# A change to a kernel

A Trainium2 kernel in Tile for eight cores. Each change is traced through the code before it is run; then its result is given, and at the end why.

## The inputs

From the reference program:

~~~python
kernel_name = 'mk_adaln_ffn_d1_seqx_r8_f92179'
_drawn_inputs = setup_float32
def setup_float32(seed: int=0):
    np.random.seed(seed)
    _w = jnp.asarray
    def _rec_inputs():
        import jax
        import jax.numpy as jnp
        _rk = jax.random.key(0)
        x = 7.22e-05 + 1 * jax.random.normal(jax.random.fold_in(_rk, 1), (16, 128, 256), jnp.float32)
        _lenS = 128 - jax.random.randint(jax.random.fold_in(_rk, 7), (16,), 0, max(1, 128 // 4) + 1, jnp.int32)
        _lenS2 = 128 - jax.random.randint(jax.random.fold_in(_rk, 8), (16,), 0, max(1, 128 // 4) + 1, jnp.int32)
        cond_2048 = jax.random.bernoulli(jax.random.fold_in(_rk, 11), 0.5063, (16, 256)).astype(jnp.float32)
        return (x, cond_2048)
    x, cond_2048 = _rec_inputs()
    def _L0_cond_setup():
        import jax, jax.numpy as jnp
        import numpy as np
        NH = 8
        NEG = -1e+30
        key = jax.random.key(0)
        k1, k2, k3, k4 = jax.random.split(key, 4)
        B, D, T = (4, 128, 256)
        x = jax.random.normal(k1, (B, D, T), dtype=jnp.float32)
        mask = jax.random.randint(k2, (B, T), 0, 2).astype(jnp.float32)
        lim = float(np.sqrt(6.0 / (D + D)))
        Wq = jax.random.uniform(k3, (D, D), dtype=jnp.float32, minval=-lim, maxval=lim)
        Wo = jax.random.uniform(k4, (D, D), dtype=jnp.float32, minval=-lim, maxval=lim)
        return {'x': x, 'mask': mask, 'Wq': Wq, 'Wo': Wo}
    _L0_cond_all = _L0_cond_setup()
    _L0_cond_in = {k: v for k, v in _L0_cond_all.items() if k in ('Wq', 'Wo')}
    del _L0_cond_all
    def _L0_ffn_setup():
        import jax, jax.numpy as jnp
        import numpy as np
        B, S, H, I, E = (2, 256, 256, 176, 8)
        TOP_K = 2
        key = jax.random.key(0)
        k0, k1, k2, k3, k4 = jax.random.split(key, 5)
        scale = float(np.sqrt(2.0 / (H + I)))
        return {'hidden_states': jax.random.normal(k0, (B, S, H), dtype=jnp.float32), 'router_w': jax.random.normal(k1, (E, H), dtype=jnp.float32) * H ** (-0.5), 'gate_w': jax.random.normal(k2, (E, I, H), dtype=jnp.float32) * scale, 'up_w': jax.random.normal(k3, (E, I, H), dtype=jnp.float32) * scale, 'down_w': jax.random.normal(k4, (E, H, I), dtype=jnp.float32) * scale}
    _L0_ffn_all = _L0_ffn_setup()
    _L0_ffn_in = {k: v for k, v in _L0_ffn_all.items() if k in ('router_w', 'gate_w', 'up_w', 'down_w')}
    del _L0_ffn_all
    return {'x': x, 'cond_2048': cond_2048, 'L0_cond_Wq': _L0_cond_in['Wq'], 'L0_cond_Wo': _L0_cond_in['Wo'], 'L0_ffn_router_w': _L0_ffn_in['router_w'], 'L0_ffn_gate_w': _L0_ffn_in['gate_w'], 'L0_ffn_up_w': _L0_ffn_in['up_w'], 'L0_ffn_down_w': _L0_ffn_in['down_w']}
def setup_float32(seed=0):
    import zlib
    import numpy as np
    out = dict(_drawn_inputs(seed))
    spreads = {}
    factors = {}
    for name, (base, spread) in spreads.items():
        noise = np.random.default_rng([zlib.crc32(name.encode()), seed]).standard_normal(out[name].shape)
        drawn = base * np.exp(spread * noise) if base else spread * noise
        out[name] = jnp.asarray(drawn.astype(out[name].dtype))
    for name, factor in factors.items():
        out[name] = (out[name] * factor).astype(out[name].dtype)
    return out
def setup_inputs():
    return {k: jnp.asarray(v).astype(jnp.bfloat16) for k, v in setup_float32(0).items()}
~~~

## The kernel

This version passes the check below.

~~~python
import concourse.bass as bass
from concourse import mybir
from concourse.masks import make_identity
from concourse.replica_groups import get_cc_xor_peer_info
F32, BF16, U32 = mybir.dt.float32, mybir.dt.bfloat16, mybir.dt.uint32
ACTF = mybir.ActivationFunctionType
ALU = mybir.AluOpType
ET = mybir.EngineType
E, I, H, NH, DK = 8, 176, 256, 8, 16
SAFE = 4 * 75.0
NJ = E * I // 128
def input_shard_spec():
    c = ("core_a", "core_b", "hbm")
    return {"x": (c, None, None), "cond_2048": (c, None)}
def kernel(tc, ins, outs):
    nc = tc.nc
    x, mask = ins["x"], ins["cond_2048"]
    out = outs[0]
    with tc.tile_pool(name="sb", bufs=1) as sb, \
         tc.tile_pool(name="wk", bufs=4) as wk, \
         tc.tile_pool(name="pt", bufs=4) as ptp, \
         tc.tile_pool(name="ps", bufs=1, space=bass.MemoryType.PSUM) as ps, \
         nc.allow_low_precision("bf16 operands"), \
         tc.manual_schedule(engines={ET.PE, ET.Activation, ET.DVE, ET.SP, ET.Pool}):
        xs = sb.tile([128, 2, 256], BF16, name="xs")
        mbc = sb.tile([128, 2, 256], BF16, name="mbc")
        wq = sb.tile([128, 128], BF16, name="wq")
        wo = sb.tile([128, 128], BF16, name="wo")
        rw = sb.tile([E, 256], BF16, name="rw")
        gT = sb.tile([128, 2, E * I], BF16, name="gT")
        uT = sb.tile([128, 2, E * I], BF16, name="uT")
        wdr = sb.tile([128, E, 2, I], BF16, name="wdr")
        wd = sb.tile([128, 2, NJ, E, 16], BF16, name="wd")
        dT = sb.tile([128, NJ, 256], BF16, name="dT")
        ident = sb.tile([128, 128], BF16, name="ident")
        nc.sync.dma_start(out=wq[:], in_=ins["L0_cond_Wq"][:, :])
        nc.scalar.dma_start(out=xs[:, 0, :], in_=x[0, :, :])
        nc.sync.dma_start(out=mbc[:], in_=mask[:, :].partition_broadcast(128))
        nc.sync.dma_start(out=xs[:, 1, :], in_=x[1, :, :])
        nc.sync.dma_start(out=wo[:], in_=ins["L0_cond_Wo"][:, :])
        make_identity(nc, ident[:])
        nc.gpsimd.dma_start(out=rw[:], in_=ins["L0_ffn_router_w"][:, :])
        nc.gpsimd.dma_start(out=wdr[:], in_=ins["L0_ffn_down_w"][:, :, :].rearrange("e (p a) i -> p e a i", a=2))
        iota = sb.tile([128, E, 16], F32, name="iota")
        nc.gpsimd.iota(iota[:], [[1, E], [0, 16]], base=0, channel_multiplier=0, allow_small_or_imprecise_dtypes=True)
        for W, n in ((gT, "gate"), (uT, "up")):
            nc.sync.dma_start_transpose(out=W[:], in_=ins[f"L0_ffn_{n}_w"][:, :, :].rearrange("e i h -> (e i) h"))
        zz = sb.tile([128, 128], BF16, name="zz")
        wqp = sb.tile([128, NH, 32], BF16, name="wqp")
        c128 = sb.tile([128, NH], BF16, name="c128")
        onesb = sb.tile([128, NH], BF16, name="onesb")
        nc.vector.memset(zz[:], 0.0)
        nc.vector.memset(wqp[:], 0.0)
        nc.vector.memset(c128[:], 1.0 / 128)
        nc.vector.memset(onesb[:], 1.0)
        oh = [sb.tile([128, E, 16], BF16, name=f"oh{b}") for b in range(2)]
        for a in range(2):
            nc.gpsimd.tensor_copy(wd[:, a].rearrange("p j e i -> p e j i"), wdr[:, :, a, :].rearrange("p e (i j) -> p e j i", i=16))
        for a in range(2):
            nc.sync.dma_start_transpose(out=dT[:, :, a * 128:(a + 1) * 128], in_=wd[:, a].rearrange("p j e i -> p (j e i)"))
        def bank(k, dt=F32, banks=1):
            n = banks * (512 if dt == F32 else 1024)
            return ps.tile([128, n], dt, name=f"bk{k}_{n}", offset=2048 * k)
        warm = bank(5)
        def warmup(n):
            for _ in range(n):
                nc.tensor.matmul(warm[:, 0:128], lhsT=zz[:], rhs=zz[:], start=True, stop=True, skip_group_check=True)
        T = lambda name, shp, dt=BF16: [sb.tile(shp, dt, name=f"{name}{b}") for b in range(2)]
        xm, nm, nxm, XT, rm = (T(n, s) for n, s in (("xm", [128, 256]), ("nm", [128, 256]), ("nxm", [128, 256]), ("XT", [128, 2, 128]), ("rm", [128, 128])))
        VM, ndl, cx, cT, y = (T(n, s) for n, s in (("VM", [128, 2, NH, 17]), ("ndl", [128, NH]), ("cx", [128, 2, NH, 16]), ("cT", [128, 256]), ("y", [128, 256])))
        wfac = T("wfac", [128, 1], F32)
        qT = [T(f"qT{b}", [128, 256]) for b in range(2)]
        woT = sb.tile([128, 128], BF16, name="woT")
        rT = sb.tile([128, 2, E], BF16, name="rT")
        hgw = lambda g: wqp[:, g * 4:(g + 1) * 4, :].rearrange("p h d -> p (h d)")
        pqs, pvs, pcs, Ps = {}, {}, {}, {}
        def qmm(b, g):
            pqs[b, g] = bank({(0, 0): 7, (0, 1): 4, (1, 0): 7, (1, 1): 6}[b, g])
            nc.tensor.matmul(pqs[b, g][:, 0:256], lhsT=hgw(g), rhs=xs[:, b, :], start=True, stop=True)
        def qcp(b, g):
            nc.vector.tensor_tensor(out=qT[b][g][:], in0=pqs[b, g][:, 0:256], in1=mbc[:, b, :], op=ALU.mult)
        def xmul(b):
            nc.vector.tensor_tensor(out=xm[b][:], in0=xs[:, b, :], in1=mbc[:, b, :], op=ALU.mult)
        def vmm(b):
            pv = bank(6 + b)[:, 0:272].rearrange("p (k h c) -> p k h c", k=2, c=17)
            for k in range(2):
                ks = slice(k * 128, (k + 1) * 128)
                nc.tensor.matmul(pv[:, k, :, 0:16], lhsT=xm[b][:, ks], rhs=wqp[:, :, 0:16], start=True, stop=True, skip_group_check=True)
                nc.tensor.matmul(pv[:, k, :, 16], lhsT=mbc[:, b, ks], rhs=c128[:], start=True, stop=True, skip_group_check=True)
            pvs[b] = pv
        def vcp(b):
            nc.vector.tensor_copy(VM[b][:], pvs[b])
        def uniform(b):
            junk = wk.tile([128, 256], BF16, name="junk")
            nx = wk.tile([128, 1], F32, name="nx")
            nd = wk.tile([128, 1], F32, name="nd")
            nc.vector.scalar_tensor_tensor(out=junk[:], in0=mbc[:, b, :], scalar=1.0, in1=xs[:, b, :], op0=ALU.subtract, op1=ALU.mult, accum_out=nx[:])
            nc.vector.tensor_scalar(out=nm[b][:], in0=mbc[:, b, :], scalar1=1.0, scalar2=None, op0=ALU.subtract, op1=ALU.add, accum_out=nd[:])
            nc.vector.tensor_scalar(out=nxm[b][:], in0=nm[b][:], scalar1=nx[:, 0:1], scalar2=None, op0=ALU.mult)
            nc.vector.tensor_scalar(out=ndl[b][:], in0=onesb[:], scalar1=nd[:, 0:1], scalar2=1.0 / 128, op0=ALU.mult, op1=ALU.mult)
        def smm(b, h2):
            g, hl = h2 // 2, (h2 % 2) * 2
            pS = bank(2 * (h2 % 2), banks=2)
            for k in range(2):
                for d in range(2):
                    r = 32 * (hl + d)
                    nc.tensor.matmul(pS[:, d * 512 + k * 256:d * 512 + (k + 1) * 256], lhsT=qT[b][g][r:r + 32, k * 128:(k + 1) * 128],
                                     rhs=qT[b][g][r:r + 32, :], start=True, stop=True)
            Ps[b, h2] = pS
        def ex(b, h2, split=False):
            P = ptp.tile([128, 2, 2, 256], BF16, name="P")
            s = Ps[b, h2][:].rearrange("p (d k q) -> p d k q", d=2, k=2)
            if split:
                for k in range(2):
                    nc.scalar.activation(P[:, :, k, :], s[:, :, k, :], ACTF.Exp, scale=0.25)
            else:
                nc.scalar.activation(P[:], s, ACTF.Exp, scale=0.25)
            Ps[b, h2] = P
        def ctx(b, h2):
            if h2 == 0:
                pcs[b] = bank(4)[:].rearrange("p (a f) -> p a f", a=2)[:, :, 0:136].rearrange("p a (h c) -> p a h c", c=17)
            for d in range(2):
                h = h2 * 2 + d
                for qt in range(2):
                    for k in range(2):
                        nc.tensor.matmul(pcs[b][:, qt, h, :], lhsT=Ps[b, h2][:, d, k, qt * 128:(qt + 1) * 128], rhs=VM[b][:, k, h, :],
                                         start=(h == 0 and qt == 0 and k == 0), stop=False, skip_group_check=True)
        bad = sb.tile([128, 2], BF16, name="bad")
        flag = sb.tile([1, 1], mybir.dt.int32, name="flag")
        sqn = sb.tile([128, 2, 2 * NH], F32, name="sqn")
        def norms(b):
            sq = wk.tile([128, 2 * NH, 16], BF16, name="sq")
            v = VM[b][:, :, :, 0:16].rearrange("p k h c -> p (k h) c")
            nc.vector.tensor_tensor(out=sq[:], in0=v, in1=v, op=ALU.mult)
            nc.vector.tensor_reduce(out=sqn[:, b, :], in_=sq[:], axis=mybir.AxisListType.X, op=ALU.add)
        def check():
            ok = wk.tile([128, 4 * NH], F32, name="ok")
            nc.vector.tensor_scalar(out=ok[:], in0=sqn[:].rearrange("p b n -> p (b n)"), scalar1=SAFE, scalar2=None, op0=ALU.is_le, op1=ALU.add, accum_out=bad[:, 0:1])
            pf = bank(7)
            nc.tensor.matmul(pf[0:1, 0:1], lhsT=bad[:, 0:1], rhs=onesb[:, 0:1], start=True, stop=True)
            nc.vector.tensor_copy(flag[:], pf[0:1, 0:1])
        def exact():
            big = wk.tile([128, 256], BF16, name="big")
            vu = wk.tile([128, 2, 128], BF16, name="vu")
            nmx = wk.tile([128, 2], F32, name="nmx")
            den = wk.tile([128, 2], F32, name="den")
            qh = wk.tile([32, 256], BF16, name="qh")
            rdn = wk.tile([128, 2, 1], F32, name="rdn")
            cxs = wk.tile([128, 2, 128], BF16, name="cxs")
            P = wk.tile([128, 2, 256], BF16, name="Pe")
            PT = wk.tile([128, 4, 128], BF16, name="PTe")
            for b in range(2):
                nc.vector.tensor_scalar(out=big[:], in0=mbc[:, b, :], scalar1=1.0, scalar2=4.0e30 / 128, op0=ALU.subtract, op1=ALU.mult)
                pv = bank(7)
                for k in range(2):
                    nc.tensor.matmul(pv[:, k * 128:(k + 1) * 128], lhsT=xs[:, b, k * 128:(k + 1) * 128], rhs=wqp[:, :, 0:16], start=(k == 0), stop=(k == 1), skip_group_check=True)
                nc.vector.tensor_copy(vu[:].rearrange("p k f -> p (k f)"), pv[:, 0:256])
                with tc.For_i(0, NH, 1) as h:
                    pq = bank(6)
                    nc.tensor.matmul(pq[0:32, 0:256], lhsT=wqp[:, bass.ds(h, 1), :].rearrange("p o c -> p (o c)"), rhs=xs[:, b, :], start=True, stop=True)
                    nc.vector.tensor_tensor(out=qh[:], in0=pq[0:32, 0:256], in1=mbc[0:32, b, :], op=ALU.mult)
                    pS = bank(2)
                    for qt in range(2):
                        qs = slice(qt * 128, (qt + 1) * 128)
                        nc.tensor.matmul(pS[:, qt * 256:(qt + 1) * 256], lhsT=mbc[:, b, qs], rhs=big[:], start=(qt == 0), stop=False, skip_group_check=True)
                        nc.tensor.matmul(pS[:, qt * 256:(qt + 1) * 256], lhsT=qh[:, qs], rhs=qh[:], start=False, stop=(qt == 1), skip_group_check=True)
                    s = pS[:].rearrange("p (a k) -> p a k", a=2)
                    nc.vector.tensor_reduce(out=nmx[:], in_=s, axis=mybir.AxisListType.X, op=ALU.max, negate=True)
                    nc.vector.tensor_scalar(out=nmx[:], in0=nmx[:], scalar1=0.25, scalar2=None, op0=ALU.mult)
                    for qt in range(2):
                        nc.scalar.activation(P[:, qt, :], s[:, qt, :], ACTF.Exp, scale=0.25, bias=nmx[:, qt:qt + 1], accum_out=den[:, qt:qt + 1])
                    pT = bank(3, BF16)
                    for n in range(4):
                        nc.tensor.transpose(pT[:, n * 128:(n + 1) * 128], P[:, n // 2, (n % 2) * 128:(n % 2 + 1) * 128], ident[:])
                    nc.vector.tensor_copy(PT[:].rearrange("p n q -> p (n q)"), pT[:, 0:512])
                    pc = bank(7)
                    for n in range(4):
                        nc.tensor.matmul(pc[:, (n // 2) * 16:(n // 2 + 1) * 16], lhsT=PT[:, n, :], rhs=vu[:, n % 2, bass.ds(h * 16, 16)], start=(n % 2 == 0), stop=(n % 2 == 1), skip_group_check=True)
                    nc.vector.reciprocal(rdn[:, :, 0], den[:])
                    nc.vector.tensor_tensor(out=cxs[:, :, bass.ds(h * 16, 16)], in0=pc[:, 0:32].rearrange("p (a c) -> p a c", a=2), in1=rdn[:].to_broadcast([128, 2, 16]), op=ALU.mult)
                if b == 0:
                    for qt in range(2):
                        nc.tensor.matmul(pcs[0][:, qt, :, 0:16], lhsT=ident[:], rhs=cxs[:, qt].rearrange("p (h c) -> p h c", c=16), start=(qt == 0), stop=False, skip_group_check=True)
                        nc.tensor.matmul(pcs[0][:, qt, :, 16], lhsT=ident[:], rhs=onesb[:], start=False, stop=(qt == 1), skip_group_check=True)
                else:
                    pT = bank(3, BF16)
                    for qt in range(2):
                        nc.tensor.transpose(pT[:, qt * 128:(qt + 1) * 128], cxs[:, qt], ident[:])
                    nc.vector.tensor_copy(nxm[1][:], pT[:, 0:256])
                    nc.vector.tensor_copy(wq1[:].rearrange("p h c -> p (h c)"), ident[:])
                    nc.vector.memset(nm[1][:], 1.0)
                    nc.vector.memset(ndl[1][:], 1.0 / 128)
                    nc.vector.memset(VM[1][:], 0.0)
                    nc.vector.memset(Ps[1, 0][:], 0.0)
                    for g in range(2):
                        nc.vector.memset(qT[1][g][:], 0.0)
        wq1 = sb.tile([128, NH, 16], BF16, name="wq1")
        def init(b):
            for qt in range(2):
                qs = slice(qt * 128, (qt + 1) * 128)
                nc.tensor.matmul(pcs[b][:, qt, :, 0:16], lhsT=nxm[b][:, qs], rhs=wq1[:] if b else wqp[:, :, 0:16], start=False, stop=False, skip_group_check=True)
                nc.tensor.matmul(pcs[b][:, qt, :, 16], lhsT=nm[b][:, qs], rhs=ndl[b][:], start=False, stop=False, skip_group_check=True)
        rcs = {}
        def recip(b):
            rcs[b] = wk.tile([128, 2, NH, 1], F32, name="rc")
            nc.vector.reciprocal(rcs[b][:], pcs[b][:, :, :, 16:17])
        def norm(b):
            nc.vector.tensor_tensor(out=cx[b][:], in0=pcs[b][:, :, :, 0:16], in1=rcs[b][:].to_broadcast([128, 2, NH, 16]), op=ALU.mult)
        pr, v8s, pms, pTs = {}, {}, {}, {}
        M = T("M", [128, E])
        def rproj(b):
            pm = bank(3 if b else 6)[:, 0:8]
            for qt in range(2):
                nc.tensor.matmul(pm, lhsT=cx[b][:, qt].rearrange("p h c -> p (h c)"), rhs=rT[:, qt, :], start=(qt == 0), stop=(qt == 1))
            pms[b] = pm
        def rmcopy(b):
            nc.vector.tensor_copy(M[b][:], pms[b])
        def ctrans(b):
            pT = bank(4 if b else 7, BF16)
            for qt in range(2):
                nc.tensor.transpose(pT[:, qt * 128:(qt + 1) * 128], cx[b][:, qt].rearrange("p h c -> p (h c)"), ident[:])
            pTs[b] = pT
        def ctcopy(b):
            nc.vector.tensor_copy(cT[b][:], pTs[b][:, 0:256])
        def rlog(b):
            pr[b] = bank(3 if b else 5)[:, 0:8]
            nc.tensor.matmul(pr[b], lhsT=woT[:], rhs=M[b][:], start=True, stop=True)
            v8s[b] = wk.tile([128, 8], F32, name="v8")
        def rmax(b):
            nc.vector.max(out=v8s[b][:], in_=pr[b])
        def rarg(b):
            i8 = wk.tile([128, 8], U32, name="i8")
            nc.vector.max_index(out=i8[:], in_max=v8s[b][:], in_values=pr[b])
            i8s[b] = i8
        def onehot(b):
            nc.vector.scalar_tensor_tensor(out=oh[b][:].rearrange("p e o -> p (e o)"), in0=iota[:].rearrange("p e o -> p (e o)"), scalar=i8s[b][:, 0:1], in1=wfac[b][:, 0:1].to_broadcast([128, 128]), op0=ALU.is_equal, op1=ALU.mult)
        def oproj(b):
            pXs[b] = bank(4 if b else 6)[:, 0:256]
            for tt in range(2):
                nc.tensor.matmul(pXs[b][:, tt * 128:(tt + 1) * 128], lhsT=cT[b][:, tt * 128:(tt + 1) * 128], rhs=woT[:], start=True, stop=True, skip_group_check=True)
        def ocopy(b):
            o = XT[b][:].rearrange("p a e -> p (a e)")
            if b:
                nc.scalar.copy(o, pXs[b])
            else:
                nc.vector.tensor_copy(o, pXs[b])
        def rmask(b):
            pOs[b] = bank(3 if b else 5, BF16)
            nc.tensor.transpose(pOs[b][:, 0:128], oh[b][:].rearrange("p e o -> p (e o)"), ident[:])
        def mcopy(b):
            nc.vector.tensor_copy(rm[b][:], pOs[b][:, 0:128])
        pXs, pOs, dzs, i8s = {}, {}, {}, {}
        def gap(b):
            dzs[b] = wk.tile([128, 1], F32, name="dz")
            nc.vector.tensor_tensor(out=dzs[b][:], in0=v8s[b][:, 0:1], in1=v8s[b][:, 1:2], op=ALU.subtract)
        ths = {}
        def tweight(b):
            ths[b] = wk.tile([128, 1], F32, name="th")
            nc.scalar.activation(ths[b][:], dzs[b][:], ACTF.Tanh, scale=0.5)
        def weight(b):
            nc.vector.tensor_scalar(out=wfac[b][:], in0=ths[b][:], scalar1=1.0, scalar2=0.5, op0=ALU.add, op1=ALU.mult)
        CH = [list(range(j, min(j + 2, NJ))) for j in range(0, NJ, 2)]
        gus, acts, pys = {}, {}, {}
        def gu(b, c):
            kg, ku = (((7, 7), (6, 6), (0, 0), (1, 1), (2, 2), (7, 7)), ((6, 6), (0, 0), (1, 1), (2, 2), (3, 0), (7, 1)))[b][c]
            if kg == ku:
                t = bank(kg)
                gus[b, c] = [t[:, s * 256:(s + 1) * 256].rearrange("p (n t) -> p n t", t=128) for s in range(2)]
            else:
                gus[b, c] = [bank(k)[:, 0:256].rearrange("p (n t) -> p n t", t=128) for k in (kg, ku)]
            for d, j in enumerate(CH[c]):
                for tt in range(2):
                    for s, W in ((0, gT), (1, uT)):
                        nc.tensor.matmul(gus[b, c][s][:, d, :], lhsT=W[:, tt].rearrange("p (n j) -> p j n", j=NJ)[:, j, :], rhs=XT[b][:, tt, :],
                                         start=(d == 0 and tt == 0 and (s == 0 or kg != ku)), stop=(s == 1 and tt == 1), skip_group_check=True)
        ts, ums = {}, {}
        def silu(b, c):
            n = len(CH[c])
            ts[b, c] = wk.tile([128, 2, 128], BF16, name="t")
            nc.scalar.activation(ts[b, c][:, 0:n], gus[b, c][0][:, 0:n], ACTF.Silu)
        def tanh(b, c):
            n = len(CH[c])
            ts[b, c] = wk.tile([128, 2, 128], BF16, name="t")
            nc.scalar.activation(ts[b, c][:, 0:n], gus[b, c][0][:, 0:n], ACTF.Tanh, scale=0.5)
        def half(b, c):
            n = len(CH[c])
            s = wk.tile([128, 2, 128], BF16, name="s")
            nc.vector.scalar_tensor_tensor(out=s[:, 0:n], in0=ts[b, c][:, 0:n], scalar=1.0, in1=gus[b, c][0][:, 0:n], op0=ALU.add, op1=ALU.mult)
            ts[b, c] = s
        def um(b, c, f=1.0):
            n = len(CH[c])
            ums[b, c] = wk.tile([128, 2, 128], BF16, name="um")
            m = rm[b][:].rearrange("p (o t) -> p o t", o=1).to_broadcast([128, n, 128])
            if f == 1.0:
                nc.vector.tensor_tensor(out=ums[b, c][:, 0:n], in0=gus[b, c][1][:, 0:n], in1=m, op=ALU.mult)
            else:
                nc.vector.scalar_tensor_tensor(out=ums[b, c][:, 0:n], in0=gus[b, c][1][:, 0:n], scalar=f, in1=m, op0=ALU.mult, op1=ALU.mult)
        def mul(b, c, eng=None):
            n = len(CH[c])
            a = acts[b, c] = wk.tile([128, 2, 128], BF16, name="a")
            (eng or nc.vector).tensor_tensor(out=a[:, 0:n], in0=ts[b, c][:, 0:n], in1=ums[b, c][:, 0:n], op=ALU.mult)
        def resid(b):
            xv = xs[:, b, :].rearrange("p (q a) -> p a q", a=2)
            pys[b] = [bank(k) for k in ((4, 6) if b else (5,))]
            for q, t in enumerate(pys[b]):
                for a in range(2):
                    w = 128 // len(pys[b])
                    nc.tensor.matmul(t[:, a * w:(a + 1) * w], lhsT=ident[:], rhs=xv[:, a, q * w:(q + 1) * w], start=(a == 0), stop=False, skip_group_check=True)
        def down(b, c):
            for d, j in enumerate(CH[c]):
                for q, t in enumerate(pys[b]):
                    w = 128 // len(pys[b])
                    nc.tensor.matmul(t[:, 0:2 * w], lhsT=acts[b, c][:, d, :], rhs=dT[:, j, :].rearrange("p (a q) -> p a q", a=2)[:, :, q * w:(q + 1) * w],
                                     start=False, stop=(j == NJ - 1), skip_group_check=True)
        def fin(b):
            for q, t in enumerate(pys[b]):
                w = 128 // len(pys[b])
                yv = y[b][:].rearrange("p (q a) -> p a q", a=2)[:, :, q * w:(q + 1) * w]
                pv = t[:, 0:2 * w].rearrange("p (a q) -> p a q", a=2)
                if b and q == 0:
                    nc.vector.tensor_copy(yv, pv)
                else:
                    nc.scalar.copy(yv, pv)
        warmup(18)
        pw = bank(6, BF16)
        nc.tensor.transpose(pw[:, 0:128], wq[:], ident[:])
        nc.vector.tensor_copy(wqp[:, :, 0:16], pw[:, 0:128].rearrange("p (h d) -> p h d", h=NH))
        nc.gpsimd.tensor_copy(wq1[:], wqp[:, :, 0:16])
        warmup(5)
        qmm(0, 0)
        qmm(0, 1)
        warmup(4)
        qcp(0, 0)
        xmul(0)
        smm(0, 0)
        ex(0, 0, True)
        qcp(0, 1)
        vmm(0)
        smm(0, 1)
        ex(0, 1)
        vcp(0)
        xmul(1)
        qmm(1, 0)
        qcp(1, 0)
        vmm(1)
        vcp(1)
        smm(0, 2)
        ex(0, 2)
        qmm(1, 1)
        norms(0)
        norms(1)
        qcp(1, 1)
        check()
        ctx(0, 0)
        smm(0, 3)
        ex(0, 3)
        uniform(0)
        ctx(0, 1)
        init(0)
        pw = bank(6, BF16)
        nc.tensor.transpose(pw[:, 0:128], wo[:], ident[:])
        for tt in range(2):
            nc.tensor.transpose(pw[:, 128 + tt * 8:136 + tt * 8], rw[:, tt * 128:(tt + 1) * 128], ident[0:E, 0:E])
        nc.vector.tensor_copy(woT[:], pw[:, 0:128])
        nc.vector.tensor_copy(rT[:], pw[:, 128:144].rearrange("p (g e) -> p g e", g=2))
        smm(1, 0)
        ex(1, 0)
        ctx(0, 2)
        warmup(6)
        ctx(0, 3)
        _, (fv,) = nc.values_load_multi_w_load_instructions(flag[0:1, 0:1], engines=[ET.PE, ET.Activation, ET.DVE, ET.Pool, ET.SP], min_val=0, max_val=4096, skip_runtime_bounds_check_because="a count of at most 4096")
        with tc.If(fv < 128 * 4 * NH, preferred_fallthrough_block=False):
            exact()
        recip(0)
        norm(0)
        smm(1, 1)
        ex(1, 1)
        uniform(1)
        warmup(4)
        smm(1, 2)
        ex(1, 2)
        rproj(0)
        ctrans(0)
        rmcopy(0)
        ctcopy(0)
        ctx(1, 0)
        init(1)
        rlog(0)
        rmax(0)
        gap(0)
        tweight(0)
        oproj(0)
        ocopy(0)
        rarg(0)
        weight(0)
        onehot(0)
        smm(1, 3)
        ex(1, 3)
        ctx(1, 1)
        gu(0, 0)
        tanh(0, 0)
        rmask(0)
        mcopy(0)
        gu(0, 1)
        tanh(0, 1)
        ctx(1, 2)
        ctx(1, 3)
        um(0, 0, 0.5)
        recip(1)
        gu(0, 2)
        silu(0, 2)
        norm(1)
        half(0, 0)
        mul(0, 0, nc.gpsimd)
        gu(0, 3)
        um(0, 1, 0.5)
        rproj(1)
        ctrans(1)
        rmcopy(1)
        ctcopy(1)
        half(0, 1)
        mul(0, 1, nc.gpsimd)
        gu(0, 4)
        silu(0, 3)
        rlog(1)
        oproj(1)
        ocopy(1)
        rmax(1)
        um(0, 2)
        mul(0, 2, nc.gpsimd)
        gap(1)
        rarg(1)
        tweight(1)
        weight(1)
        silu(0, 4)
        gu(0, 5)
        silu(0, 5)
        um(0, 3)
        mul(0, 3, nc.gpsimd)
        resid(0)
        down(0, 0)
        onehot(1)
        um(0, 4)
        mul(0, 4, nc.gpsimd)
        gu(1, 0)
        um(0, 5)
        mul(0, 5, nc.gpsimd)
        down(0, 1)
        rmask(1)
        mcopy(1)
        silu(1, 0)
        recv = [sb.tile([128, 8, 256], BF16, name=f"recv{b}") for b in range(2)]
        ov = out[:, :, :].rearrange("(r b) p t -> b p r t", r=8)
        GR = ((1, 6), (6, 8))
        def send(b):
            for arm in tc.SwitchCoreId([ET.Pool, ET.SP], n=128):
                r = arm.logical % 8
                if r:
                    info = get_cc_xor_peer_info(arm.logical, r, node_id_4=arm.node_id_4)
                    slot = cc.sems[2 * b + (r >= GR[1][0])]
                    for hs in (slice(0, 128), slice(128, 256)):
                        cc.remote_dma(recv[b][:, r, hs], y[b][:, hs], remote_sem=slot, pid=info.peer_pid, routing_id=info.peer_routing_id,
                                      dma_engine_mask=info.peer_dma_mask)
                else:
                    cnt = [2 * sum(bin(get_cc_xor_peer_info(arm.logical + q, q, node_id_4=arm.node_id_4).peer_dma_mask).count("1") for q in range(*g)) for g in GR]
                    if b == 0:
                        cc.wait_entry_barrier(synchronizes=[recv[0][:], recv[1][:]])
                    nc.sync.dma_start(out=ov[b, :, 0], in_=y[b][:])
                    for g in range(2):
                        rs = slice(*GR[g])
                        cc.wait_inc(cc.sems[2 * b + g], cnt[g], acquire=[recv[b][:, rs]])
                        nc.sync.dma_start(out=ov[b, :, rs], in_=recv[b][:, rs])
        with tc.collective(replica_groups=[list(range(8))], shared_outs=[recv[0][:], recv[1][:]], sems=4) as cc:
            um(1, 0)
            mul(1, 0)
            gu(1, 1)
            silu(1, 1)
            um(1, 1)
            down(0, 2)
            gu(1, 2)
            silu(1, 2)
            mul(1, 1)
            um(1, 2)
            mul(1, 2, nc.gpsimd)
            down(0, 3)
            down(0, 4)
            gu(1, 3)
            down(0, 5)
            silu(1, 3)
            fin(0)
            send(0)
            um(1, 3)
            gu(1, 4)
            silu(1, 4)
            um(1, 4)
            mul(1, 3)
            resid(1)
            down(1, 0)
            gu(1, 5)
            silu(1, 5)
            mul(1, 4)
            um(1, 5)
            mul(1, 5)
            down(1, 1)
            down(1, 2)
            down(1, 3)
            down(1, 4)
            down(1, 5)
            fin(1)
            send(1)
~~~

## The check

Each version is built for the chip and then run in the instruction-level simulator with its race detector on. The run must end, and the outputs must be finite and agree with the reference within bounds. A version can fail by a data race, a semaphore race, a deadlock, NaN or inf, wrong values, a read of memory that it has not written, or a refusal by the build. The simulator fills memory that was never written with NaN and refuses most reads of bytes that still belong to an earlier tile. Tile gives a tile its slot at its first write; tiles of one tag take their slots in the order in which the code first writes them, while other ready work may be reordered; a deadlock over slots is found when the kernel is built.

## Change 1, to the kernel above

~~~diff
--- before.py
+++ after.py
@@ -47,6 +47,10 @@
             nc.sync.dma_start_transpose(out=W[:], in_=ins[f"L0_ffn_{n}_w"][:, :, :].rearrange("e i h -> (e i) h"))
         zz = sb.tile([128, 128], BF16, name="zz")
         wqp = sb.tile([128, NH, 32], BF16, name="wqp")
+        hsel = sb.tile([128, 4], BF16, name="hsel")
+        nc.vector.memset(hsel[:], 0.0)
+        for n in range(4):
+            nc.vector.memset(hsel[n * 32:(n + 1) * 32, n:n + 1], 1.0)
         c128 = sb.tile([128, NH], BF16, name="c128")
         onesb = sb.tile([128, NH], BF16, name="onesb")
         nc.vector.memset(zz[:], 0.0)
@@ -98,9 +102,9 @@
             nc.vector.tensor_scalar(out=nm[b][:], in0=mbc[:, b, :], scalar1=1.0, scalar2=None, op0=ALU.subtract, op1=ALU.add, accum_out=nd[:])
             nc.vector.tensor_scalar(out=nxm[b][:], in0=nm[b][:], scalar1=nx[:, 0:1], scalar2=None, op0=ALU.mult)
             nc.vector.tensor_scalar(out=ndl[b][:], in0=onesb[:], scalar1=nd[:, 0:1], scalar2=1.0 / 128, op0=ALU.mult, op1=ALU.mult)
-        def smm(b, h2):
+        def smm(b, h2, pS=None):
             g, hl = h2 // 2, (h2 % 2) * 2
-            pS = bank(2 * (h2 % 2), banks=2)
+            pS = pS or bank(2 * (h2 % 2), banks=2)
             for k in range(2):
                 for d in range(2):
                     r = 32 * (hl + d)
@@ -127,16 +131,23 @@
                                          start=(h == 0 and qt == 0 and k == 0), stop=False, skip_group_check=True)
         bad = sb.tile([128, 2], BF16, name="bad")
         flag = sb.tile([1, 1], mybir.dt.int32, name="flag")
-        sqn = sb.tile([128, 2, 2 * NH], F32, name="sqn")
-        def norms(b):
-            sq = wk.tile([128, 2 * NH, 16], BF16, name="sq")
-            v = VM[b][:, :, :, 0:16].rearrange("p k h c -> p (k h) c")
-            nc.vector.tensor_tensor(out=sq[:], in0=v, in1=v, op=ALU.mult)
-            nc.vector.tensor_reduce(out=sqn[:, b, :], in_=sq[:], axis=mybir.AxisListType.X, op=ALU.add)
-        def check():
+        sqT = [[sb.tile([128, 256], BF16, name=f"sqT{b}{g}") for g in range(2)] for b in range(2)]
+        def square(b, g, eng):
+            eng.tensor_tensor(out=sqT[b][g][:], in0=qT[b][g][:], in1=qT[b][g][:], op=ALU.mult)
+        def norms():
+            pns[0] = bank(6)
+            n = 0
+            for b in range(2):
+                for g in range(2):
+                    for k in range(2):
+                        nc.tensor.matmul(pns[0][:, n:n + 4], lhsT=sqT[b][g][:, k * 128:(k + 1) * 128], rhs=hsel[:], start=(n == 0), stop=(n == 28), skip_group_check=True)
+                        n += 4
+        pns = {}
+        def compare():
             ok = wk.tile([128, 4 * NH], F32, name="ok")
-            nc.vector.tensor_scalar(out=ok[:], in0=sqn[:].rearrange("p b n -> p (b n)"), scalar1=SAFE, scalar2=None, op0=ALU.is_le, op1=ALU.add, accum_out=bad[:, 0:1])
-            pf = bank(7)
+            nc.vector.tensor_scalar(out=ok[:], in0=pns[0][:, 0:32], scalar1=SAFE, scalar2=None, op0=ALU.is_le, op1=ALU.add, accum_out=bad[:, 0:1])
+        def count():
+            pf = bank(6)
             nc.tensor.matmul(pf[0:1, 0:1], lhsT=bad[:, 0:1], rhs=onesb[:, 0:1], start=True, stop=True)
             nc.vector.tensor_copy(flag[:], pf[0:1, 0:1])
         def exact():
@@ -194,6 +205,7 @@
                     nc.vector.memset(Ps[1, 0][:], 0.0)
                     for g in range(2):
                         nc.vector.memset(qT[1][g][:], 0.0)
+                    smm(1, 1, Ps[1, 1])
         wq1 = sb.tile([128, NH, 16], BF16, name="wq1")
         def init(b):
             for qt in range(2):
@@ -336,44 +348,50 @@
         ex(0, 0, True)
         qcp(0, 1)
         vmm(0)
+        square(0, 0, nc.gpsimd)
+        square(0, 1, nc.gpsimd)
         smm(0, 1)
         ex(0, 1)
         vcp(0)
         xmul(1)
         qmm(1, 0)
         qcp(1, 0)
-        vmm(1)
-        vcp(1)
+        qmm(1, 1)
+        qcp(1, 1)
+        warmup(1)
         smm(0, 2)
         ex(0, 2)
-        qmm(1, 1)
-        norms(0)
-        norms(1)
-        qcp(1, 1)
-        check()
+        square(1, 0, nc.vector)
+        square(1, 1, nc.vector)
         ctx(0, 0)
+        warmup(3)
+        norms()
+        vmm(1)
         smm(0, 3)
         ex(0, 3)
         uniform(0)
+        compare()
+        vcp(1)
         ctx(0, 1)
+        count()
         init(0)
         pw = bank(6, BF16)
         nc.tensor.transpose(pw[:, 0:128], wo[:], ident[:])
         for tt in range(2):
             nc.tensor.transpose(pw[:, 128 + tt * 8:136 + tt * 8], rw[:, tt * 128:(tt + 1) * 128], ident[0:E, 0:E])
-        nc.vector.tensor_copy(woT[:], pw[:, 0:128])
-        nc.vector.tensor_copy(rT[:], pw[:, 128:144].rearrange("p (g e) -> p g e", g=2))
         smm(1, 0)
         ex(1, 0)
         ctx(0, 2)
-        warmup(6)
+        smm(1, 1)
+        warmup(4)
         ctx(0, 3)
         _, (fv,) = nc.values_load_multi_w_load_instructions(flag[0:1, 0:1], engines=[ET.PE, ET.Activation, ET.DVE, ET.Pool, ET.SP], min_val=0, max_val=4096, skip_runtime_bounds_check_because="a count of at most 4096")
         with tc.If(fv < 128 * 4 * NH, preferred_fallthrough_block=False):
             exact()
         recip(0)
         norm(0)
-        smm(1, 1)
+        nc.vector.tensor_copy(woT[:], pw[:, 0:128])
+        nc.vector.tensor_copy(rT[:], pw[:, 128:144].rearrange("p (g e) -> p g e", g=2))
         ex(1, 1)
         uniform(1)
         warmup(4)
~~~

### Trace

1. Hunks in order.
 - New `hsel` [128,4] BF16, filled by five DVE memsets.
 - `smm` takes an optional `pS`; without it, `bank(2 * (h2 % 2), banks=2)` as before.
 - `sqn`, the old `norms` and `check` go. New: four `sqT` tiles [128,256], `square`, a PE-based `norms` on bank 6, `compare`, and `count` on bank 6 (was 7).
 - `exact` gains `smm(1, 1, Ps[1, 1])` for b == 1.
 - The schedule changes: `qmm(1,1)`/`qcp(1,1)` earlier, `vmm(1)`/`vcp(1)` later, `smm(1,1)` before the `If`, and the copies into `woT` and `rT` after the `If`.

2. `hsel`. `memset(hsel[:], 0.0)` writes all 512 elements; then n = 0..3 writes 1.0 at partitions 0-31, 32-63, 64-95 and 96-127 of column n. Start partitions are quadrant starts and everything is on DVE, with Tile adding the write-after-write waits. The result is a block selector, fully written before `norms` reads it.

3. Are the squares legal and written? `square(0, 0, nc.gpsimd)` and `square(0, 1, nc.gpsimd)` use SBUF only, which suits GpSimd. `qT[0][0]` and `qT[0][1]` come from `qcp(0,0)` and `qcp(0,1)`, both earlier. `square(1, g, nc.vector)` follows `qcp(1,0)` and `qcp(1,1)`. All four `sqT` tiles are written before `norms()`.

4. New count. For (b,g,k) = (0,0,0), n = 0: lhsT is `sqT[0][0][:,0:128]`, rhs [128,4], out columns 0:4, start True. A middle trip (1,0,0) has n = 16 and columns 16:20. The last, (1,1,1), has n = 28 and columns 28:32, stop True. The first matmul clears the written-bits over bank 6 on all four quadrants; the later columns are disjoint and find clear bits, so they overwrite, as the Trainium skill's PSUM page gives for groups sharing a bank. Columns 0:32 are all written. Rows 16-31 of each 32-row head are zero because `wqp` is padded with zeros, so each column is a head's squared norm.

5. Does the total still meet `128 * 4 * NH` = 4096? `compare` reads [128,32] and its add-accumulate gives at most 32, exact in BF16. 128 × 32 = 4096, so the constant agrees. Typical norms: Wq variance is about 0.153²/3 = 0.0078, times 128 inputs gives 1 per element and 16 per head, far below 300. The branch is not expected to be taken.

6. Bank 6 before the `If`: the first `pw` (read by the copy into `wqp`), `vmm(0)` (read by `vcp(0)`), `qmm(1,1)` (read by `qcp(1,1)`), `norms` (read by `compare`), `pf` (read by the flag copy), then `pw` again. Each reader is written before the next occupant. On PE the count matmul waits for DVE's `compare`, which waits for `norms`, earlier on PE. No cycle. Bank 7: `qmm(0,0)`, read by `qcp(0,0)`, `qmm(1,0)`, read by `qcp(1,0)`, then `vmm(1)`, read by `vcp(1)`; closed.

7. `VM[1]` is now written by `vcp(1)` after `compare`; its first reader is `ctx(1,0)`, long after. `VM[0]` is written before `ctx(0,0)`. The tag `P` has four slots: `ex(0,0..3)` fill them, `ex(1,0)` reuses the slot freed by `ctx(0,0)`, `ex(1,1)` that of `ctx(0,1)`. Both are issued earlier.

8. `smm(1,1)` takes banks 2 and 3. Their former holder is `smm(0,3)`, read by `ex(0,3)` earlier. So the normal path gets its slot. Its tile is `Ps[1,1]`, and its reader `ex(1,1)` now stands after the `If`. It is therefore live across `exact()`.

9. What does `exact` take? In the head loop: `pq = bank(6)`, `pS = bank(2)`, `pT = bank(3, BF16)`, `pc = bank(7)`; before the loop `pv = bank(7)`; in the b == 1 arm `pT = bank(3, BF16)` again. Bank 2 is bytes 4096-6143 and bank 3 is 6144-8191: exactly the bytes of the live `Ps[1,1]`. Before the change `smm(1,1)` came after the `If`, so nothing held them there.

10. Does the recompute `smm(1, 1, Ps[1, 1])` settle it? On values yes: `qT[1]` is zeroed first and the matmuls refill both banks with zeros. On slot life it makes matters worse: it is another access to the old tile after `pS` and `pT` have been placed over it. A tile's release depends on all its accessors, so `Ps[1,1]` is released only after `ex(1,1)`.

11. Follow the slot in program order under `manual_schedule`. The first write of `pS` in `exact` is a PE matmul and needs banks 2 free, hence `Ps[1,1]` released. The release needs `smm(1,1,Ps[1,1])`, later on PE in the same block, and `ex(1,1)` on ACT after the block. PE would wait for an instruction behind itself: a cycle, independent of `fv`, since slots are assigned when the kernel is built.

12. The same for `pw`. `nc.tensor.transpose(pw[:, 0:128], wo[:], ident[:])` writes bank 6 before the `If`; `nc.vector.tensor_copy(woT[:], pw[:, 0:128])` and the `rT` copy now read after `norm(0)`, after the `If`. In `exact` the first `pq` matmul needs bank 6 while `pw` is held. Its release is behind DVE instructions after the block, and DVE inside the block must read `pq` first. This is a second cycle, met earlier in program order than the bank 2 one, with no recompute. Were the bytes shared freely, a taken branch would give wrong `woT` and `rT`.

13. Could explicit `offset=2048 * k` exempt these tiles from liveness? The printed lines do not show how an offset tile is checked. In the earlier version no two live tiles shared a bank, so it gives no instance of overlap. If offsets only produced byte-level dependencies, the build would pass, and with the branch untaken the outputs would be right.

14. After the `If`: `woT`, `rT` are written before `rproj(0)`, `rlog(0)`, `oproj(0)`; `rproj(0)` takes bank 6 after both copies. `warmup` stays on bank 5, whose next user is `rlog(0)`. Nothing wrong there.

15. Weighing: the normal path's numbers and banks are sound. The fault is live PSUM tiles, `pw` first and `Ps[1,1]` second, across a block that allocates the same banks; by the slot rule both are waits that never end, certain on every schedule and expected when the kernel is built. The uncertainty is the treatment of offset tiles. The forecast is a deadlock over slots.

Verdict before the run: it deadlocks (chance of passing: 36 in 100).

### Result

The version deadlocked.

~~~text
concourse.bass_interp.DeadlockException: Deadlock detected!
Tile bk6_512_398 (needed by I-371, BassTileConditionalBlock from kernel.py::389) is waiting for a slot of tag 'offset=12288 bytes=2048 bufs=1 align_bytes=32' of pool 'ps' (bufs=1); all of that tag's slots are held by bk6_1024_328.
If the tiles on a line above must be live at the same time, raise bufs= for their tag or give some of them another tag.
If tiles on the same bytes must be live at the same time, give one of them other bytes, for example with offset= or a larger ring window.
Core 0, ins I-485, InstReciprocal from kernel.py::218 deadlocked waiting for instruction I-425, InstMatmult from kernel.py::194 to complete in instruction I-485
Core 0, ins I-485, InstReciprocal from kernel.py::218 deadlocked waiting for instruction I-424, InstMatmult from kernel.py::195 to complete in instruction I-485
Core 0, ins I-485, InstReciprocal from kernel.py::218 deadlocked waiting for instruction I-426, InstMatmult from kernel.py::195 to complete in instruction I-485
Core 0, ins I-485, InstReciprocal from kernel.py::218 deadlocked waiting for instruction I-423, InstMatmult from kernel.py::194 to complete in instruction I-485
Core 0, ins I-485, InstReciprocal from kernel.py::218 deadlocked waiting for instruction I-371, BassTileConditionalBlock from kernel.py::389 to start in instruction I-485
Core 0, ins I-486, InstTensorTensor from kernel.py::220 deadlocked waiting for instruction I-425, InstMatmult from kernel.py::194 to complete in instruction I-486
Core 0, ins I-486, InstTensorTensor from kernel.py::220 deadlocked waiting for instruction I-485, InstReciprocal from kernel.py::218 to complete in instruction I-486
Core 0, ins I-486, InstTensorTensor from kernel.py::220 deadlocked waiting for instruction I-424, InstMatmult from kernel.py::195 to complete in instruction I-486
[cut]
~~~

## Trying a fix

Step 12: `bk6_512_398` is `pq`, needed by block I-371; `bk6_1024_328` is `pw`, read after it. Step 9 names the same slip for `Ps[1,1]`. `exact` must avoid banks 2, 3 and 6; 0, 1 and 7 are free, which keeps the moved copies and early `smm(1, 1)`.

~~~diff
--- before.py
+++ after.py
@@ -168,8 +168,8 @@
                 nc.vector.tensor_copy(vu[:].rearrange("p k f -> p (k f)"), pv[:, 0:256])
                 with tc.For_i(0, NH, 1) as h:
-                    pq = bank(6)
+                    pq = bank(7)
                     nc.tensor.matmul(pq[0:32, 0:256], lhsT=wqp[:, bass.ds(h, 1), :].rearrange("p o c -> p (o c)"), rhs=xs[:, b, :], start=True, stop=True)
                     nc.vector.tensor_tensor(out=qh[:], in0=pq[0:32, 0:256], in1=mbc[0:32, b, :], op=ALU.mult)
-                    pS = bank(2)
+                    pS = bank(0)
                     for qt in range(2):
                         qs = slice(qt * 128, (qt + 1) * 128)
@@ -181,5 +181,5 @@
                     for qt in range(2):
                         nc.scalar.activation(P[:, qt, :], s[:, qt, :], ACTF.Exp, scale=0.25, bias=nmx[:, qt:qt + 1], accum_out=den[:, qt:qt + 1])
-                    pT = bank(3, BF16)
+                    pT = bank(1, BF16)
                     for n in range(4):
                         nc.tensor.transpose(pT[:, n * 128:(n + 1) * 128], P[:, n // 2, (n % 2) * 128:(n % 2 + 1) * 128], ident[:])
@@ -195,5 +195,5 @@
                         nc.tensor.matmul(pcs[0][:, qt, :, 16], lhsT=ident[:], rhs=onesb[:], start=False, stop=(qt == 1), skip_group_check=True)
                 else:
-                    pT = bank(3, BF16)
+                    pT = bank(1, BF16)
                     for qt in range(2):
                         nc.tensor.transpose(pT[:, qt * 128:(qt + 1) * 128], cxs[:, qt], ident[:])
~~~

Banks 0 and 1 end their earlier use at `ex(1, 0)` and bank 7 at `vcp(1)`, all before the block. Inside it, `qh` reads `pq` before `pc` takes bank 7. Banks 2 to 6 then stay with `Ps[1,1]`, `pcs[0]`, `warm` and `pw`. The new risk is the recompute into a tile live across the block, or a later slot wait so far hidden; neither shows in the printed order, so a pass is likely. Chance of passing: 85 in 100.

The patched version passed the check.

The pass confirms that `exact` on banks 0, 1 and 7 clears every slot wait the build would find; the patched version was not run on a chip. It cures the fault and gives up no part of the change. Moving `pq` and moving `pS` and `pT` were not tested apart, so the run does not prove that both are needed. Nor does it show that the branch was taken, so the recompute's values stay untested.

## Why change 1 failed

The deciding rule is that tiles placed by offset on the same bytes hold them in program order of first writes, each until its last use, and that an `If` is scheduled as one unit, which is stated of Tile. A reader after the block therefore keeps its tile's bank from every other tile that the body writes, whatever `fv` would be. Before the change the `woT` and `rT` copies stood before the `If` and `smm(1, 1)` after it, so no tile was held across the block on a bank that `exact` took.

On a chip. The build stops while the instructions are being ordered, so no program exists and nothing reaches a chip.

The trace in hindsight. Step 12 decided it. The result settles step 13's doubt: tiles with an offset are held to a slot with bufs=1. Step 12's "DVE inside the block must read `pq` first" is not needed; the message has the block itself waiting to start. Steps 9 to 11 name a second overlap, on banks 2 and 3, which was not run alone; the patched version still keeps `Ps[1,1]` live across the block but no longer takes its banks in `exact()`.

To carry over. When a use of a PSUM tile is moved past a conditional block, or its first write is moved ahead of one, list every bank that the block's body takes for its own tiles and check that no tile written before the block and still used after it holds one of them, even if the branch is not expected to run.
